# A change to a kernel

A Trainium2 kernel in raw Bass. Each change is traced through the code before it is run; then its result is given, and at the end why.

## The inputs

The reference program's inputs, by name, type and shape:

~~~text
x: float32 [16, 256, 128]
ctx_1024: float32 [16, 1601, 128]
mask_SxS2_ik0: int32 [256, 1601]
mask_BxS2_bk0: bool [16, 1601]
L0_xattn_Wk: float32 [128, 128]
L0_xattn_bk: float32 [128]
L0_xattn_Wq: float32 [128, 128]
L0_xattn_bq: float32 [128]
L0_xattn_Wv: float32 [128, 128]
L0_xattn_bv: float32 [128]
L0_xattn_Wp: float32 [128, 128]
L0_xattn_bp: float32 [128]
L0_ffn_router_w: float32 [128, 16]
L0_ffn_router_b: float32 [16]
L0_ffn_w1: float32 [16, 128, 256]
L0_ffn_b1: float32 [16, 256]
L0_ffn_w2: float32 [16, 256, 128]
L0_ffn_b2: float32 [16, 128]
L1_xattn_ln_x_g: float32 [128]
L1_xattn_ln_x_b: float32 [128]
L1_xattn_ln_l_g: float32 [128]
L1_xattn_ln_l_b: float32 [128]
L1_xattn_q_gamma: float32 [64]
L1_xattn_k_gamma: float32 [64]
L1_xattn_W_q: float32 [128, 128]
L1_xattn_W_kv: float32 [128, 256]
L1_xattn_W_out: float32 [128, 128]
L1_xattn_b_out: float32 [128]
L1_ffn_gate_w: float32 [128, 32]
L1_ffn_shared_gate_w: float32 [128, 256]
L1_ffn_shared_up_w: float32 [128, 256]
L1_ffn_shared_down_w: float32 [256, 128]
L1_ffn_routed_gate_w: float32 [32, 128, 256]
L1_ffn_routed_up_w: float32 [32, 128, 256]
L1_ffn_routed_down_w: float32 [32, 256, 128]
~~~

## The kernel

This version passes the check below. Parts that the changes do not touch are left out, as marked.

~~~python
from contextlib import ExitStack
import concourse.bass as bass
from concourse import mybir
F32 = mybir.dt.float32
BF16 = mybir.dt.bfloat16
I32 = mybir.dt.int32
U32 = mybir.dt.uint32
U8 = mybir.dt.uint8
ALU = mybir.AluOpType
ACT = mybir.ActivationFunctionType
AX = mybir.AxisListType.X
P = 128
B, S, E = 16, 256, 128
QT = S // P
NT = B * QT
KEYS = 1601
W = 512
NW = -(-KEYS // W)
KT = W // P
START = [max(KEYS - W * (NW - w), 0) for w in range(NW)]
FIRST_OWN = KEYS - W * (NW - 1)
# ... lines 22 to 24 left out
EPS = 1e-5
ONE = 1
class Alloc:
# ... lines 28 to 31 left out
        for sem in self.sems:
# ... lines 33 to 38 left out
    def sb(self, name, shape, dt=F32):
        return self.stack.enter_context(self.nc.sbuf_tensor(name, shape, dt))
    def ps(self, name, shape, dt=F32):
        return self.stack.enter_context(self.nc.psum_tensor(name, shape, dt))
    def sem(self, name):
        self.sems.append(self.nc.alloc_semaphore(name))
        return self.sems[-1]
class Awaited:
    def __init__(self, eng, sem, name, step=1):
        self.eng, self.sem, self.step = eng, sem, step
        self.value = eng.alloc_register(name)
        eng.reg_mov(self.value, ONE + step)
    def at(self):
        return self.eng.snap(self.value)
    def wait(self, at=None):
        self.eng.wait_ge(self.sem, self.at() if at is None else at)
        self.eng.reg_add(self.value, self.value, self.step)
class Steps:
    def __init__(self, eng, sem, base=0):
        self.eng, self.sem, self.base, self.n = eng, sem, base, 0
    def mark(self, ins):
        self.n += 1
        ins.then_inc(self.sem, 1)
    def settle(self):
        self.eng.wait_ge(self.sem, self.base + self.n)
# ... lines 64 to 66 left out
        loaded, zeroed, made = a.sem("x_loaded"), a.sem("ident_zeroed"), a.sem("ident_made")
        block = st.enter_context(nc.Block())
        @block.sync
        def _(sp):
            sp.dma_start(x_sb[:], x.rearrange("b (t p) e -> p (b t) e", p=P)).then_inc(loaded, 16)
            sp.wait_ge(loaded, 16)
        @block.gpsimd
        def _(pool):
            pool.memset(ident[:], 0.0).then_inc(zeroed, 1)
            pool.wait_ge(zeroed, 1)
            pool.affine_select(out=ident[:], in_=ident[:], compare_op=ALU.not_equal, fill=1.0, base=0,
                               pattern=[[-1, P]], channel_multiplier=1).then_inc(made, 1)
            pool.wait_ge(made, 1)
# ... lines 80 to 85 left out
        stats = a.sb(tag + "_stats", [P, tiles, 6])
        mv = a.sb(tag + "_mv", [P, tiles, 2])
        var = a.sb(tag + "_var", [P, tiles])
        rstd = a.sb(tag + "_rstd", [P, tiles])
        shift = a.sb(tag + "_shift", [P, tiles])
        expo = a.sb(tag + "_expo", [P, tiles])
        counted, merged, var_ready, root_ready = (a.sem(tag + n) for n in ("_counted", "_merged", "_varr", "_root"))
# ... lines 93 to 97 left out
        block = st.enter_context(nc.Block())
# ... lines 99 to 125 left out
        def _(pool):
            pool.memset(expo[:], -0.5).then_inc(expo_set, 1)
            pool.wait_ge(expo_set, 1)
            for p in range(PARTS):
                of = slice(part * p, part * (p + 1))
                pool.wait_ge(var_ready, p + 1)
                pool.tensor_tensor(rstd[:, of], var[:, of], expo[:, of], ALU.pow).then_inc(root_ready, 1)
# ... lines 133 to 152 left out
            def _(pe):
                for g in range(tiles // 4):
                    pe.wait_ge(normed, 2 * (g + 1))
                    pe.wait_ge(normed_act, 2 * (g + 1))
                    if g >= 2:
                        pe.wait_ge(moved, g - 1)
                    for t in range(4):
                        mm = pe.transpose(pt[g % 2][:, t, :], dst[:, 4 * g + t, :], ident[:])
                    mm.then_inc(turned, 1)
def start_loads(nc, loaded, columns=(), rows=(), others=()):
    with ExitStack() as st:
        block = st.enter_context(nc.Block())
        @block.sync
        def _(sp):
            for src, dst in columns:
                sp.dma_start(dst, src.rearrange("(p o) -> p o", o=1)).then_inc(loaded, 16)
            for src, dst in rows:
                sp.dma_start(dst, src.partition_broadcast(P)).then_inc(loaded, 16)
            for src, dst in others:
                sp.dma_start(dst, src).then_inc(loaded, 16)
    return len(columns) + len(rows) + len(others)
def await_loads(nc, loaded, count):
    with ExitStack() as st:
        block = st.enter_context(nc.Block())
        @block.sync
        def _(sp):
            sp.wait_ge(loaded, 16 * count)
# ... lines 180 to 189 left out
        block = st.enter_context(nc.Block())
# ... lines 191 to 225 left out
        best = a.sb("m_best", [P, QT, NW])
        some = a.sb("m_some", [P, QT])
        need = a.sb("m_need", [P, QT, NW])
        row = a.sb("m_row", [QT * NW, 1])
        turned_sb = a.sb("m_turned_sb", [QT * NW, P])
        line = a.sb("m_line", [1, QT * NW])
# ... lines 232 to 235 left out
        steps, turned, topped, line_ps, masked, keys_ps, keys_sb, rows_sb = (
            a.sem(n) for n in ("m_steps", "m_turn", "m_top", "m_line_ps", "m_masked", "m_keys_ps", "m_keys_sb", "m_rows_sb"))
        block = st.enter_context(nc.Block())
# ... lines 239 to 280 left out
        def _(act):
            for g in range(NW * KT // 2):
                act.wait_ge(keys_ps, g + 1)
                act.activation(maskT[:, g // 2, 2 * (g % 2):2 * (g % 2) + 2, :], pw[g % 2][:],
                               ACT.Copy).then_inc(keys_sb, 1)
                act.activation(mask_bf[:, g % 2, g // 2, :], mneg[:, g % 2, g // 2, :], ACT.Copy).then_inc(rows_sb, 1)
            act.wait_ge(keys_sb, NW * KT // 2)
            act.wait_ge(rows_sb, NW * QT)
# ... lines 289 to 305 left out
HQ = 4 * QT
# ... lines 307 to 312 left out
DV = D0 + 1
# ... lines 314 to 319 left out
    ctx_rows = ctx.rearrange("b k e -> (b k) e")
# ... lines 321 to 324 left out
        parts = a.sb("parts", [P, 2, PARTS0, W], BF16)
        zeros = a.sb("a0_zeros", [P, S])
# ... lines 327 to 351 left out
        sem = {n: a.sem("a0_" + n) for n in (
            "rows_set q_ps q_sb q_split q_stored0 q_stored1 q_stacked k_split k_stored k_stacked "
            "ctx_loaded ctxT_ps ctxT_sb k_ps k_sb v_ps v_sb s_ps s_sb m_ready m_zeroed mask_moved "
            "p_ps p_act diff_ready o_ps o_sb oT_ps acc_done alpha_ready heads_ready headsT_ps headsT_sb "
            "y_ps x_biased x_done dve_steps pool_steps state_ready").split()}
        a.start_at_one()
        block = st.enter_context(nc.Block())
        CHUNKS = NT * P // W
# ... lines 360 to 406 left out
                sp.dma_start(k_parts.rearrange("c p k -> p c k"), parts[:, 0, :, :]).then_inc(sem["k_stored"], 16)
                sp.wait_ge(sem["k_stored"], ONE + (done + 1) * 16)
# ... lines 409 to 439 left out
                pool.wait_ge(sem["k_stored"], ONE + win * 16)
# ... lines 441 to 483 left out
            def turn_context(win):
                pe.wait_ge(sem["ctx_loaded"], ONE + (win + 1) * 16)
                for k in range(KT):
                    mm = pe.transpose(ps_m[:, k * P:(k + 1) * P], ctx_sb[:, k, :], ident[:])
                mm.then_inc(sem["ctxT_ps"], 1)
# ... lines 489 to 579 left out
                                pe.wait_ge(sem["v_sb"], ONE + done + 1)
# ... lines 581 to 595 left out
                            pe.wait_ge(sem["v_sb"], ONE + done + 2)
# ... lines 597 to 607 left out
            pe.wait_ge(sem["v_sb"], ONE + 1)
# ... lines 609 to 636 left out
            def move_context(win):
                act.wait_ge(sem["ctxT_ps"], ONE + win + 1)
                act.wait_ge(sem["v_ps"], ONE + win)
                act.activation(ctxT[:], ps_m[:], ACT.Copy).then_inc(sem["ctxT_sb"], 1)
            def move_keys(win):
                act.wait_ge(sem["k_ps"], ONE + win + 1)
                act.wait_ge(sem["k_split"], ONE + win)
                act.activation(whole[:, 0, :], ps_m[:], ACT.Identity, bias=bk).then_inc(sem["k_sb"], 1)
            def move_values(win, half):
                act.wait_ge(sem["v_ps"], ONE + win + 1)
                act.activation(v[:, half, :, :, 0:D0], ps_m[:].rearrange("p (k h d) -> p k h d", k=KT, d=D0),
                               ACT.Copy).then_inc(sem["v_sb"], 1)
# ... lines 649 to 830 left out
E0, K0, I0 = 16, 4, 256
CH = 512
CT = CH // P
def l0_router(nc, x_sb, xlnT, ident, rw, rb, b2, weight):
    with ExitStack() as st:
# ... lines 836 to 842 left out
        total = a.sb("r_total", [P, NT])
# ... lines 844 to 849 left out
        block = st.enter_context(nc.Block())
# ... lines 851 to 868 left out
        def _(act):
            act.wait_ge(s_centred, 1)
            act.activation(e[:], logits[:], ACT.Exp).then_inc(s_exp, 1)
            for g in range(NT // 4):
                act.wait_ge(s_turn, g + 1)
                act.wait_ge(s_bias, g)
                act.activation(wT[:], ps_w[0:E0, :, :], ACT.Copy).then_inc(s_moved, 1)
        @block.vector
        def _(dve):
# ... lines 878 to 914 left out
            s.settle()
            dve.tensor_tensor(weight[:], e[:], per_tile(total), ALU.mult).then_inc(s_weight, 1)
            for g in range(NT // 4):
                dve.wait_ge(s_bias, g + 1)
# ... lines 919 to 933 stand in the diff
                if not (isinstance(u, int) and u < 2):
                    pe.wait_ge(h_sb, ONE + u * 2 - 2)
                for half in range(2):
                    mm = pe.matmul(ps_h[e % 2][:, half, :], w1[:, e, half * P:(half + 1) * P],
                                   xlnT[:, bass.ds(c * CH, CH)], start=True, stop=True)
                    mm.then_inc(h_ps, 1)
            def down(u, e):
                pe.wait_ge(h_sb, ONE + u * 2 + 2)
                if e >= 2:
                    pe.wait_ge(y_added, ONE + u * CT - CT)
                else:
                    pe.wait_ge(y_added, ONE + u * CT - CT * e)
                for t in range(CT):
                    for half in range(2):
# ... lines 948 to 954 stand in the diff
                    pe.matmul(ps_h[0][:, half, :], w1[:, 0, half * P:(half + 1) * P], xlnT[:, bass.ds(c * CH, CH)],
                              start=True, stop=True).then_inc(h_ps, 1)
                for e in range(E0):
                    if e + 1 < E0:
                        if e == 0:
                            pe.wait_ge(h_sb, ONE + u0 * 2)
                            for half in range(2):
                                pe.matmul(ps_h[1][:, half, :], w1[:, 1, half * P:(half + 1) * P],
                                          xlnT[:, bass.ds(c * CH, CH)], start=True, stop=True).then_inc(h_ps, 1)
# ... lines 964 to 972 stand in the diff
                        act.wait_ge(y_ps, ONE + u - 1)
                    else:
                        act.wait_ge(y_ps, ONE + u - e)
                    for half in range(2):
# ... lines 977 to 985 stand in the diff
                    if e:
                        dve.wait_ge(y_added, ONE + u * CT)
                    for t in range(CT):
                        x_t = x_sb[:, bass.ds(c * CT + t, 1), :].rearrange("p o e -> p (o e)")
# ... lines 990 to 1042 stand in the diff
    NORMS = 2 if latents else 1
    HALVES = range(2)
    with ExitStack() as st:
        a = Alloc(nc, st)
        rows = a.sb(tag + "rows", [P, 2, GT, E]) if context else None
        stats = a.sb(tag + "stats", [P, 2, GT, 6])
        mv = a.sb(tag + "mv", [P, 2, GT, 2])
        var = a.sb(tag + "var", [P, 2, GT])
        rstd = a.sb(tag + "rstd", [P, 2, GT])
        off = a.sb(tag + "off", [P, 2, GT])
        expo = a.sb(tag + "expo", [P, NORMS * GT * H1])
        xn = a.sb(tag + "xn", [P, 2, GT, E])
        xnT = a.sb(tag + "xnT", [P, 2, GT * P])
        sq = a.sb(tag + "sq", [P, 2, NORMS, GT, E])
        ms = a.sb(tag + "ms", [P, 2, NORMS * GT * H1])
        rms = a.sb(tag + "rms", [P, 2, NORMS * GT * H1])
        normed_rows = a.sb(tag + "nr", [P, 2, NORMS, GT, E])
        if context:
            kT_out = a.sb(tag + "kT_out", [P, 2, GT * P])
            v_out = a.sb(tag + "v_out", [P, 2, GT, E])
        ps_x, ps_k, ps_v = ([a.ps(f"{tag}ps_{n}{h}", [P, GT, P]) for h in HALVES] for n in "xkv")
        ps_q = [a.ps(f"{tag}ps_q{h}", [P, GT, P]) for h in HALVES] if latents else None
        ps_kq = [ps_k, ps_q]
        sem = [{n: a.sem(f"{tag}{n}{h}") for n in (
            "loaded stats_ready var_ready rstd_ready xn_ready xnT_ps xnT_sb kv_ps sq_sb v_sb ms_ready rms_ready "
            "nr_ready nT_ps nT_sb k_stored v_stored").split()} for h in HALVES]
        expo_set, steps = a.sem(tag + "expo_set"), a.sem(tag + "steps")
        a.start_at_one()
        block = st.enter_context(nc.Block())
        counts = {}
        def each(eng, body):
            if latents:
                with eng.Fori(0, NT // GT // 2) as g:
                    body(g, g, 0)
                return
            n = counts[eng] = eng.alloc_register(tag + "n")
            eng.reg_mov(n, 0)
# ... lines 1080 to 1087 stand in the diff
                return
            ctx_rows = context[0].rearrange("b k e -> (b k) e")
            def body(done, g, w):
                for h in HALVES:
                    at = sp.snap((g * 2 + h) * KEYS + START[w])
                    sp.wait_ge(sem[h]["xn_ready"], ONE + done)
                    sp.dma_start(rows[:, h, :, :], ctx_rows[bass.ds(at, W), :].rearrange(
                        "(t p) e -> p t e", p=P)).then_inc(sem[h]["loaded"], 16)
            each(sp, body)
        @block.gpsimd
        def _(pool):
            pool.memset(expo[:], -0.5).then_inc(expo_set, 1)
            pool.wait_ge(expo_set, ONE + 1)
            def body(done, g, w):
                for h in HALVES:
                    pool.wait_ge(sem[h]["var_ready"], ONE + done + 1)
                    pool.tensor_tensor(rstd[:, h, :], var[:, h, :], expo[:, 0:GT],
                                       ALU.pow).then_inc(sem[h]["rstd_ready"], 1)
                for h in HALVES:
                    pool.wait_ge(sem[h]["ms_ready"], ONE + done + 1)
                    pool.tensor_tensor(rms[:, h, :], ms[:, h, :], expo[:], ALU.pow).then_inc(sem[h]["rms_ready"], 1)
            each(pool, body)
            if context:
                for h in HALVES:
                    pool.wait_ge(sem[h]["v_stored"], ONE + pool.snap(counts[pool]) * 16)
                    pool.wait_ge(sem[h]["k_stored"], ONE + pool.snap(counts[pool]) * 16)
        @block.tensor
        def _(pe):
            def body(done, g, w):
                for h in HALVES:
                    pe.wait_ge(sem[h]["xn_ready"], ONE + done + 1)
                    for i in range(GT):
                        mm = pe.transpose(ps_x[h][:, i, :], xn[:, h, i, :], ident[:])
                    mm.then_inc(sem[h]["xnT_ps"], 1)
                for h in HALVES:
                    pe.wait_ge(sem[h]["xnT_sb"], ONE + done + 1)
                    pe.wait_ge(sem[h]["nT_sb"], ONE + done)
                    pe.wait_ge(sem[h]["v_sb"], ONE + done)
# ... lines 1126 to 1131 left out
                    mm.then_inc(sem[h]["kv_ps"], 1)
                for h in HALVES:
                    pe.wait_ge(sem[h]["nr_ready"], ONE + done + 1)
# ... lines 1135 to 1137 left out
                    mm.then_inc(sem[h]["nT_ps"], 1)
# ... lines 1139 to 1143 left out
                    act.wait_ge(sem[h]["xnT_ps"], ONE + done + 1)
                    act.activation(xnT[:, h, :], ps_x[h][:].rearrange("p t q -> p (t q)"), ACT.Identity,
                                   bias=shift[:], scale=gain[:]).then_inc(sem[h]["xnT_sb"], 1)
                for h in HALVES:
                    act.wait_ge(sem[h]["kv_ps"], ONE + done + 1)
# ... lines 1149 to 1151 left out
                    mm.then_inc(sem[h]["sq_sb"], 1)
                for h in HALVES:
                    if context:
                        act.wait_ge(sem[h]["v_stored"], ONE + done * 16)
# ... lines 1156 to 1158 left out
                    act.activation(v_to, ps_v[h][:], ACT.Copy).then_inc(sem[h]["v_sb"], 1)
# ... lines 1160 to 1162 left out
                        act.wait_ge(sem[h]["nT_ps"], ONE + done + 1)
                        act.wait_ge(sem[h]["k_stored"], ONE + done * 16)
                        act.activation(kT_out[:, h, :], ps_k[h][:].rearrange("p t q -> p (t q)"), ACT.Copy,
                                       scale=gk[:]).then_inc(sem[h]["nT_sb"], 1)
                        act.wait_ge(sem[h]["v_sb"], ONE + done + 1)
                        act.dma_start(context[3][bass.ds(at, 1), w, :, :].rearrange("o p c -> (o p) c"),
                                      v_out[:, h, :, :].rearrange("p t e -> p (t e)")).then_inc(sem[h]["v_stored"], 16)
                        act.wait_ge(sem[h]["nT_sb"], ONE + done + 1)
                        act.dma_start(context[2][bass.ds(at, 1), w, :, :].rearrange("o p c -> (o p) c"),
                                      kT_out[:, h, :]).then_inc(sem[h]["k_stored"], 16)
                    else:
                        act.wait_ge(sem[h]["nT_ps"], ONE + done + 1)
# ... lines 1175 to 1178 left out
                                       scale=latents[2][:]).then_inc(sem[h]["nT_sb"], 1)
# ... lines 1180 to 1184 left out
            stats_in = [Awaited(dve, sem[h]["stats_ready"], f"{tag}stats_at{h}") for h in HALVES]
# ... lines 1186 to 1194 left out
                        dve.wait_ge(sem[h]["loaded"], ONE + (done + 1) * 16)
                    for i in range(GT):
                        ins = dve.bn_stats(stats[:, h, i, :], row(h, i))
                    ins.then_inc(sem[h]["stats_ready"], 1)
# ... lines 1199 to 1203 left out
                                      ALU.add).then_inc(sem[h]["var_ready"], 1)
                for h in HALVES:
                    dve.wait_ge(sem[h]["rstd_ready"], ONE + done + 1)
# ... lines 1207 to 1209 left out
                    dve.wait_ge(sem[h]["xnT_ps"], ONE + done)
# ... lines 1211 to 1213 left out
                    ins.then_inc(sem[h]["xn_ready"], 1)
                for h in HALVES:
                    dve.wait_ge(sem[h]["sq_sb"], ONE + done + 1)
# ... lines 1217 to 1220 left out
                                      ALU.max).then_inc(sem[h]["ms_ready"], 1)
# ... lines 1222 to 1233 left out
def l1_attention(nc, x_sb, ident, flags, mask, qT, klT, vl, kT_dram, v_dram, wout, bout, probsT):
    mask_flat = mask.rearrange("b k -> (b k)")
    PT = 2 * QT
# ... lines 1237 to 1357 left out
                def window(w):
                    win = pe.snap(m)
                    pe.wait_ge(sem["k_loaded"], ONE + (win + 1) * 32)
                    pe.wait_ge(sem["v_loaded"], ONE + (win + 1) * 32)
                    source(pe.snap(n), half, KT, lambda c: kT[:, c, :], lambda c, k, h: v[:, c, k, h * D1:(h + 1) * D1])
                    pe.reg_add(n, n, 1)
                    pe.reg_add(m, m, 1)
# ... lines 1365 to 1394 left out
            def window(w):
                source(act.snap(n), KT)
                act.reg_add(n, n, 1)
# ... lines 1398 to 1521 left out
TP = -(-TILES // 2)
SLOTS = 2 * TP * P
def l1_route(nc, xln, xlnT, gate, position, expert_of, n_tiles):
    with ExitStack() as st:
# ... lines 1526 to 1552 left out
        def _(pool):
            pool.iota(num[:], [[1, E1]], base=0, channel_multiplier=0).then_inc(consts, 1)
            pool.iota(tile_num[:], [[1, 2 * TP]], base=0, channel_multiplier=0).then_inc(consts, 1)
            pool.memset(ones[:], 1.0).then_inc(consts, 1)
            pool.memset(below[:], 1.0).then_inc(consts, 1)
            pool.wait_ge(consts, 4)
            pool.affine_select(out=below[:], in_=below[:], compare_op=ALU.is_gt, fill=0.0, base=0,
                               pattern=[[1, P]], channel_multiplier=-1).then_inc(consts, 1)
# ... lines 1561 to 1574 left out
        def _(act):
            act.wait_ge(best_ready, 1)
            act.activation(score[:], best[:], ACT.Sigmoid).then_inc(scored, 1)
        @block.vector
        def _(dve):
# ... lines 1580 to 1622 left out
            step, at = 1, 0
            while step < E1:
# ... lines 1625 to 1627 left out
                at, step = 1 - at, step * 2
# ... lines 1629 to 1640 left out
            s.mark(dve.tensor_tensor(before[cur][:], before[cur][:], size[:].unsqueeze(1).broadcast_to(full), ALU.add))
            s.settle()
            s.mark(dve.tensor_tensor(before[cur][:], before[cur][:], hot[:], ALU.mult))
            s.settle()
            s.mark(dve.tensor_reduce(slot[:], before[cur][:], AX, ALU.add))
# ... lines 1646 to 1667 stand in the diff
        a = Alloc(nc, st)
        act_g = a.sb("s_act_g", [P, 2, CH])
        hid = a.sb("s_hid", [P, 2, CH])
        ps_g = a.ps("s_ps_g", [P, 2, CH])
        ps_u = a.ps("s_ps_u", [P, 2, CH])
        ps_y = [a.ps(f"s_ps_y{i}", [P, CT, E]) for i in range(1)]
        g_ps, u_ps, g_sb, hid_ready, y_ps, y_added = (a.sem("s_" + n) for n in "g_ps u_ps g_sb hid y_ps y_added".split())
        a.start_at_one()
        block = st.enter_context(nc.Block())
        CHUNKS = NT * P // CH
        @block.gpsimd
        def _(pool):
            pool.wait_ge(cleared, 16 * n_cleared)
            for t in range(NT):
                pool.indirect_dma_start(sorted_x, bass.IndirectOffsetOnAxis(ap=position[:, t:t + 1], axis=0),
                                        xln[:, t, :], None).then_inc(sent, 16)
            pool.wait_ge(sent, 16 * NT)
        @block.tensor
        def _(pe):
            with pe.Fori(0, CHUNKS) as c:
                for bank, off, free, seen in ((ps_g, 0, g_sb, g_ps), (ps_u, I1, hid_ready, u_ps)):
                    pe.wait_ge(free, ONE + c * 2)
                    for half in range(2):
                        pe.matmul(bank[:, half, :], wgu[:, off + half * P:off + (half + 1) * P],
                                  xlnT[:, bass.ds(c * CH, CH)], start=True, stop=True).then_inc(seen, 1)
                pe.wait_ge(hid_ready, ONE + c * 2 + 2)
                pe.wait_ge(y_added, ONE + c)
# ... lines 1695 to 1700 left out
        def _(act):
            with act.Fori(0, CHUNKS) as c:
                for half in range(2):
                    act.wait_ge(g_ps, ONE + c * 2 + half + 1)
                    act.wait_ge(hid_ready, ONE + c * 2)
                    act.activation(act_g[:, half, :], ps_g[:, half, :], ACT.Silu).then_inc(g_sb, 1)
# ... lines 1707 to 1817 left out
        def _(act):
            def up(i, half):
                act.wait_ge(sem["gu_ps"], ONE + i + 1)
                if not first(i):
                    act.wait_ge(sem["hid_ready"], ONE + i - 1)
                act.activation(act_g[:, half, :, :], ps_gu[half][:, :, 0:I1], ACT.Silu).then_inc(sem["act_ready"], 1)
            def down(i, half):
                act.wait_ge(sem["hidT_ps"], ONE + i + 1)
                act.activation(hidT[:, half, :, :, :], ps_h[:], ACT.Copy).then_inc(sem["hidT_sb"], 1)
            pipeline(act, (0, down), (1, up))
# ... lines 1828 to 1846 left out
        def _(pool):
            count = pool.value_load(n_tiles[0:1, 0:1], min_val=NT, max_val=TILES)
            pool.wait_ge(sem["stored0"], ONE + (count + 3) // 4 * 16)
            pool.wait_ge(sem["stored1"], ONE + (count + 1) // 4 * 16)
# ... lines 1851 to 1859 left out
        def _(pool):
            for t in range(NT):
                pool.indirect_dma_start(got[:, t, :], None, sorted_y, bass.IndirectOffsetOnAxis(
                    ap=position[:, t:t + 1], axis=0)).then_inc(fetched[t // per], 16)
        @block.vector
        def _(dve):
            for g in range(GROUPS):
                dve.wait_ge(fetched[g], 16 * per)
                part = slice(g * per, (g + 1) * per)
                dve.tensor_tensor(x_sb[:, part, :], x_sb[:, part, :], got[:, part, :], ALU.add).then_inc(added, 1)
        @block.sync
        def _(sp):
            for g in range(GROUPS):
                sp.wait_ge(added, g + 1)
                part = slice(g * per, (g + 1) * per)
                sp.dma_start(out.rearrange("b (t p) e -> p (b t) e", p=P)[:, part, :],
                             x_sb[:, part, :]).then_inc(stored, 16)
            sp.wait_ge(stored, 16 * GROUPS)
# ... lines 1878 to 1888 left out
        def _(dve):
            dve.tensor_scalar(column, column, factor, None, ALU.mult).then_inc(done, 1)
            dve.wait_ge(done, 1)
def build_program(nc, d, out):
    flag_scratch = nc.dram_tensor("flag_scratch", (B, NW), F32, kind="Internal").ap()
    kT_scratch = nc.dram_tensor("kT_scratch", (B, NW, P, W), F32, kind="Internal").ap()
    v_scratch = nc.dram_tensor("v_scratch", (B, NW, P, W), F32, kind="Internal").ap()
    sorted_x = nc.dram_tensor("sorted_x", (SLOTS, E), F32, kind="Internal").ap()
    sorted_y = nc.dram_tensor("sorted_y", (SLOTS, E), F32, kind="Internal").ap()
    q_parts = nc.dram_tensor("q_parts", (B, PARTS0, P, S), BF16, kind="Internal").ap()
    k_parts = nc.dram_tensor("k_parts", (3, P, W), BF16, kind="Internal").ap()
    with ExitStack() as whole:
        keep = Alloc(nc, whole)
        x_sb = keep.sb("x_sb", [P, NT, E])
# ... lines 1903 to 1905 left out
        with ExitStack() as st:
            a = Alloc(nc, st)
            xlnT = a.sb("xlnT0", [P, NT * P])
            mask_bf = a.sb("mask_bf", [P, QT, NW, W], BF16)
            flags = a.sb("flags0", [1, 2 * NW], I32)
# ... lines 1911 to 1915 left out
            with ExitStack() as early:
# ... lines 1917 to 1919 left out
                raw_mask, raw_weights = e.sb("raw_mask", [P, QT, KEYS], I32), e.sb("raw_weights", [P, 4, P])
                weights_loaded, mask_loaded = e.sem("weights_loaded"), e.sem("mask_loaded")
                n_weights = start_loads(
                    nc, weights_loaded, columns=[(d["L0_xattn_bv"], bv[:])],
                    rows=[(d["L0_xattn_bp"], bp[:])],
# ... lines 1925 to 1932 left out
            l0_attention(nc, x_sb, xlnT, xln[:], mask_bf, maskT, flags, ident, ident_bf, d["ctx_1024"],
                         (wqT, wkT, wvT, wpT, bqk[:, 0:1], bqk[:, 1:2]), bias_row, q_parts, k_parts)
        small = Alloc(nc, whole)
        ctx_gain, ctx_shift, lat_gain, lat_shift, gq, gk = (
            small.sb("a1" + n, [P, 1]) for n in "ctx_gain ctx_shift lat_gain lat_shift gq gk".split())
# ... lines 1938 to 1944 stand in the diff
            xlnT = a.sb("xlnT1", [P, NT * P])
            rw, rb = a.sb("rw", [P, E0]), a.sb("rb", [P, E0])
# ... lines 1947 to 1952 stand in the diff
            with nc.allow_non_contiguous_dma(reason="biases by feature, 16 KB in all"):
                n_experts = start_loads(nc, experts_loaded, others=[
                    (d["L0_ffn_w1"].rearrange("e h i -> h e i"), w1[:]),
                    (d["L0_ffn_w2"].rearrange("e (t p) h -> p e t h", p=P), w2[:]),
                    (d["L0_ffn_b1"].rearrange("e (t p) -> p e t", p=P), b1[:])])
                n_small = start_loads(nc, small_loaded, columns=[
                    (d["L1_xattn_ln_x_g"], ctx_gain[:]), (d["L1_xattn_ln_x_b"], ctx_shift[:]),
                    (d["L1_xattn_ln_l_g"], lat_gain[:]), (d["L1_xattn_ln_l_b"], lat_shift[:]),
                    (d["L1_xattn_k_gamma"], gk[0:D1, :]), (d["L1_xattn_k_gamma"], gk[D1:, :]),
                    (d["L1_xattn_q_gamma"], gq[0:D1, :]), (d["L1_xattn_q_gamma"], gq[D1:, :])],
                    rows=[(d["L1_xattn_b_out"], bout[:])],
# ... lines 1964 to 1985 stand in the diff
            l1_project(nc, "l_", ident, lat_gain, lat_shift, wkv, gk, latents=(xln, wq, gq, qT, klT, vl))
            l1_attention(nc, x_sb, ident, flags, d["mask_BxS2_bk0"], qT, klT, vl, kT_scratch, v_scratch, wout, bout,
                         xln[:].rearrange("p (c j k) q -> p c j k q", c=2, j=PAIRS))
        with ExitStack() as st:
            a = Alloc(nc, st)
            xlnT = a.sb("xlnT3", [P, NT * P])
# ... lines 1992 to 2002 left out
            await_loads(nc, wgu_loaded, n_wgu)
            await_loads(nc, wd_loaded, n_wd)
# ... lines 2005 to 2021 left out
~~~

## The check

Each version is built for the chip and then run in the instruction-level simulator with its race detector on. The run must end, and the outputs must be finite and agree with the reference within bounds. A version can fail by a data race, a semaphore race, a deadlock, NaN or inf, wrong values, a read of memory that it has not written, or a refusal by the build. The simulator fills memory that was never written with NaN and refuses most reads of bytes that still belong to an earlier tile. The race detector takes semaphore waits and drains, with what follows from them, as order. Queue order serves between TensorE's matmuls and transposes, except in the row-tile case below; on another engine it does not order a compute instruction's write after an earlier compute instruction's read, whatever the distance. It also counts as data races, when nothing orders them, two engines on one PSUM bank and 32-partition quadrant, reads included; two matmuls from different row tiles of one tiling mode into one bank and quadrant; and two Pool instructions in which different Q7 cores both read or both write the same 16 partitions, the cores being counted from each operand's start partition. A wait on an engine's compute instruction covers its earlier compute instructions. Most reads of SBUF or PSUM bytes last written under another tensor's name are refused, padding included.

## Change 1, to the kernel above

~~~diff
--- before.py
+++ after.py
@@ -919,15 +919,78 @@
                 dve.tensor_tensor(x_sb[:, 4 * g:4 * g + 4, :], x_sb[:, 4 * g:4 * g + 4, :], ps_b[:],
                                   ALU.add).then_inc(s_added, 1)
             dve.wait_ge(s_added, NT // 4)
-def l0_experts(nc, x_sb, xlnT, w1, b1, w2, weight):
+H1, D1 = 2, 64
+PAIRS = H1 * QT
+RMS_EPS = 1e-8
+SCALE1 = float(D1) ** -0.5
+GT = 4
+LK = S // P
+def l0_experts(nc, x_sb, xlnT, w1, b1, w2, weight, ident, ctx, gain, shift, wkv, gk, kT_dram, v_dram, raw_mask,
+               flag_scratch, flags, tables, cleared):
+    LASTW = NW - 1
+    NORM_WAYS = GT * H1
+    ctx_rows = ctx.rearrange("b k e -> (b k) e")
     with ExitStack() as st:
         a = Alloc(nc, st)
         hid = a.sb("e_hid", [P, 2, 2, CH])
+        zeros = a.sb("e_zeros", [P, 8, E])
+        rows = a.sb("e_rows", [P, 2, GT, E])
+        stats, mv = a.sb("e_stats", [P, GT, 6]), a.sb("e_mv", [P, GT, 2])
+        var, rstd, off = (a.sb("e_" + n, [P, GT]) for n in "var rstd off".split())
+        expo = a.sb("e_expo", [P, NORM_WAYS])
+        xn, xnT = a.sb("e_xn", [P, GT, E]), a.sb("e_xnT", [P, GT * P])
+        sq = a.sb("e_sq", [P, GT, E])
+        ms, rms = a.sb("e_ms", [P, NORM_WAYS]), a.sb("e_rms", [P, NORM_WAYS])
+        normed_rows = a.sb("e_nr", [P, GT, E])
+        kT_out, v_out = a.sb("e_kT_out", [P, 2, GT * P]), a.sb("e_v_out", [P, 2, GT, E])
+        best, seen = a.sb("f_best", [B, NW]), a.sb("f_seen", [B, NW])
+        line = a.sb("f_line", [1, B * NW])
+        bits = a.sb("f_bits", [1, NW, B // 2])
+        word = a.sb("f_word", [1, B // 2 + 1])
         ps_h = [a.ps(f"e_ps_h{i}", [P, 2, CH]) for i in range(2)]
         ps_y = [a.ps(f"e_ps_y{i}", [P, CT, E]) for i in range(2)]
+        ps_xv, ps_k = a.ps("e_ps_xv", [P, GT, P]), a.ps("e_ps_k", [P, GT, P])
         h_ps, h_sb, y_ps, y_added = (a.sem("e_" + n) for n in "h_ps h_sb y_ps y_added".split())
+        c_sem = {n: a.sem("ec_" + n) for n in (
+            "loaded0 loaded1 stats_ready var_ready rstd_ready xn_ready xnT_ps xnT_sb kv_ps sq_sb v_sb ms_ready "
+            "rms_ready nr_ready nT_ps nT_sb k_stored0 k_stored1 v_stored0 v_stored1 consts").split()}
+        f_steps, f_stored, f_loaded, c_steps = (a.sem(n) for n in "f_steps f_stored f_loaded ec_steps".split())
         a.start_at_one()
         block = st.enter_context(nc.Block())
+        CHUNKS = NT * P // CH
+        PER = E0 // 2
+        spots = lambda e: (e // PER, e % PER)
+        @block.sync
+        def _(sp):
+            sp.wait_ge(f_steps, ONE + 2 * NW)
+            sp.dma_start(flag_scratch, seen[:]).then_inc(f_stored, 16)
+            sp.wait_ge(f_stored, ONE + 16)
+            sp.dma_start(line[:], flag_scratch.rearrange("b w -> (b w)").unsqueeze(0)).then_inc(f_loaded, 16)
+            sp.wait_ge(c_sem["consts"], ONE + 2)
+            with sp.Fori(0, CHUNKS) as c:
+                for half in range(2):
+                    at = sp.snap((c * 2 + half) * KEYS + START[LASTW])
+                    sp.wait_ge(c_sem["xn_ready"], ONE + c * 2 + half - 1)
+                    sp.dma_start(rows[:, half, :, :], ctx_rows[bass.ds(at, W), :].rearrange(
+                        "(t p) e -> p t e", p=P)).then_inc(c_sem[f"loaded{half}"], 16)
+                    row = sp.snap(c * (8 * P))
+                    sp.dma_start(tables[half][bass.ds(row, 8 * P), :].rearrange("(p t) e -> p t e", p=P),
+                                 zeros[:]).then_inc(cleared, 16)
+            sp.wait_ge(cleared, 16 * CHUNKS * len(tables))
+            for half in range(2):
+                sp.wait_ge(c_sem[f"v_stored{half}"], ONE + CHUNKS * 16)
+                sp.wait_ge(c_sem[f"k_stored{half}"], ONE + CHUNKS * 16)
+        @block.gpsimd
+        def _(pool):
+            pool.memset(expo[:], -0.5).then_inc(c_sem["consts"], 1)
+            pool.wait_ge(c_sem["consts"], ONE + 1)
+            pool.memset(zeros[:], 0.0).then_inc(c_sem["consts"], 1)
+            pool.wait_ge(c_sem["consts"], ONE + 2)
+            with pool.Fori(0, B) as i:
+                pool.wait_ge(c_sem["var_ready"], ONE + i + 1)
+                pool.tensor_tensor(rstd[:], var[:], expo[:, 0:GT], ALU.pow).then_inc(c_sem["rstd_ready"], 1)
+                pool.wait_ge(c_sem["ms_ready"], ONE + i + 1)
+                pool.tensor_tensor(rms[:], ms[:], expo[:], ALU.pow).then_inc(c_sem["rms_ready"], 1)
         @block.tensor
         def _(pe):
             def up(u, c, e):
@@ -948,7 +1011,25 @@
                         mm = pe.matmul(ps_y[e % 2][:, t, :], hid[:, e % 2, half, t * P:(t + 1) * P], w2[:, e, half, :],
                                        start=(half == 0), stop=(half == 1))
                 mm.then_inc(y_ps, 1)
-            with pe.Fori(0, NT * P // CH) as c:
+            def turn_context(i):
+                pe.wait_ge(c_sem["xn_ready"], ONE + i + 1)
+                pe.wait_ge(c_sem["v_sb"], ONE + i)
+                for t in range(GT):
+                    mm = pe.transpose(ps_xv[:, t, :], xn[:, t, :], ident[:])
+                mm.then_inc(c_sem["xnT_ps"], 1)
+            def project_context(i):
+                pe.wait_ge(c_sem["xnT_sb"], ONE + i + 1)
+                pe.wait_ge(c_sem["nT_sb"], ONE + i)
+                for bank, weights in ((ps_k, wkv[:, 0:E]), (ps_xv, wkv[:, E:])):
+                    for t in range(GT):
+                        mm = pe.matmul(bank[:, t, :], xnT[:, t * P:(t + 1) * P], weights, start=True, stop=True)
+                mm.then_inc(c_sem["kv_ps"], 1)
+            def turn_keys(i):
+                pe.wait_ge(c_sem["nr_ready"], ONE + i + 1)
+                for t in range(GT):
+                    mm = pe.transpose(ps_k[:, t, :], normed_rows[:, t, :], ident[:])
+                mm.then_inc(c_sem["nT_ps"], 1)
+            with pe.Fori(0, CHUNKS) as c:
                 u0 = c * E0
                 for half in range(2):
                     pe.wait_ge(h_sb, ONE + u0 * 2)
@@ -964,9 +1045,42 @@
                         else:
                             up(u0 + e + 1, c, e + 1)
                     down(u0 + e, e)
+                    half, spot = spots(e)
+                    if spot == 2:
+                        turn_context(c * 2 + half)
+                    if spot == 3:
+                        project_context(c * 2 + half)
+                    if spot == 6:
+                        turn_keys(c * 2 + half)
         @block.scalar
         def _(act):
-            with act.Fori(0, NT * P // CH) as c:
+            def move_context(i):
+                act.wait_ge(c_sem["xnT_ps"], ONE + i + 1)
+                act.activation(xnT[:], ps_xv[:].rearrange("p t q -> p (t q)"), ACT.Identity, bias=shift[:],
+                               scale=gain[:]).then_inc(c_sem["xnT_sb"], 1)
+            def square_keys(i):
+                act.wait_ge(c_sem["kv_ps"], ONE + i + 1)
+                act.wait_ge(c_sem["ms_ready"], ONE + i)
+                act.activation(sq[:], ps_k[:], ACT.Square).then_inc(c_sem["sq_sb"], 1)
+            def move_values(i, c, half):
+                act.wait_ge(c_sem[f"v_stored{half}"], ONE + c * 16)
+                act.activation(v_out[:, half, :, :], ps_xv[:], ACT.Copy).then_inc(c_sem["v_sb"], 1)
+            def store_values(i, half):
+                at = act.snap(i)
+                act.wait_ge(c_sem["v_sb"], ONE + i + 1)
+                act.dma_start(v_dram[bass.ds(at, 1), LASTW, :, :].rearrange("o p c -> (o p) c"),
+                              v_out[:, half, :, :].rearrange("p t e -> p (t e)")).then_inc(c_sem[f"v_stored{half}"], 16)
+            def move_keys(i, c, half):
+                act.wait_ge(c_sem["nT_ps"], ONE + i + 1)
+                act.wait_ge(c_sem[f"k_stored{half}"], ONE + c * 16)
+                act.activation(kT_out[:, half, :], ps_k[:].rearrange("p t q -> p (t q)"), ACT.Copy,
+                               scale=gk[:]).then_inc(c_sem["nT_sb"], 1)
+            def store_keys(i, half):
+                at = act.snap(i)
+                act.wait_ge(c_sem["nT_sb"], ONE + i + 1)
+                act.dma_start(kT_dram[bass.ds(at, 1), LASTW, :, :].rearrange("o p c -> (o p) c"),
+                              kT_out[:, half, :]).then_inc(c_sem[f"k_stored{half}"], 16)
+            with act.Fori(0, CHUNKS) as c:
                 for e in range(E0):
                     u = c * E0 + e
                     if e >= 2:
@@ -977,9 +1091,70 @@
                         act.wait_ge(h_ps, ONE + u * 2 + half + 1)
                         act.activation(hid[:, e % 2, half, :], ps_h[e % 2][:, half, :], ACT.Gelu,
                                        bias=b1[:, e, half:half + 1]).then_inc(h_sb, 1)
+                    half, spot = spots(e)
+                    i = c * 2 + half
+                    if spot == 3:
+                        move_context(i)
+                    if spot == 4:
+                        square_keys(i)
+                        move_values(i, c, half)
+                    if spot == 5:
+                        store_values(i, half)
+                    if spot == 7:
+                        move_keys(i, c, half)
+                        store_keys(i, half)
         @block.vector
         def _(dve):
-            with dve.Fori(0, NT * P // CH) as c:
+            total = dve.alloc_register("ec_steps_at")
+            stats_in = Awaited(dve, c_sem["stats_ready"], "ec_stats_at")
+            f = Steps(dve, f_steps, ONE)
+            for w in range(NW):
+                own = FIRST_OWN if w == 0 else W
+                f.mark(dve.tensor_reduce(best[:, w:w + 1], raw_mask[:, START[w]:START[w] + own], AX, ALU.max))
+            f.settle()
+            for w in range(NW):
+                f.mark(dve.tensor_scalar(seen[:, w:w + 1], best[:, w:w + 1], 0.0, float(2 ** w), ALU.not_equal,
+                                         ALU.mult))
+            dve.reg_mov(total, ONE)
+            def row_stats(i, c, half):
+                s = Steps(dve, c_steps, dve.snap(total))
+                at = stats_in.at()
+                dve.wait_ge(c_sem[f"loaded{half}"], ONE + (c + 1) * 16)
+                for t in range(GT):
+                    ins = dve.bn_stats(stats[:, t, :], rows[:, half, t, :])
+                ins.then_inc(c_sem["stats_ready"], 1)
+                stats_in.wait(at)
+                for t in range(GT):
+                    s.mark(dve.bn_aggr(mv[:, t, :], stats[:, t, :]))
+                s.settle()
+                dve.tensor_scalar(var[:], mv[:, :, 1], EPS, None, ALU.add).then_inc(c_sem["var_ready"], 1)
+                dve.reg_add(total, total, s.n)
+            def norm_rows(i, half):
+                s = Steps(dve, c_steps, dve.snap(total))
+                dve.wait_ge(c_sem["rstd_ready"], ONE + i + 1)
+                s.mark(dve.scalar_tensor_tensor(off[:], mv[:, :, 0], -1.0, rstd[:], ALU.mult, ALU.mult))
+                s.settle()
+                dve.wait_ge(c_sem["xnT_ps"], ONE + i)
+                for t in range(GT):
+                    ins = dve.tensor_scalar(xn[:, t, :], rows[:, half, t, :], rstd[:, t:t + 1], off[:, t:t + 1],
+                                            ALU.mult, ALU.add)
+                ins.then_inc(c_sem["xn_ready"], 1)
+                dve.reg_add(total, total, s.n)
+            def mean_squares(i):
+                s = Steps(dve, c_steps, dve.snap(total))
+                dve.wait_ge(c_sem["sq_sb"], ONE + i + 1)
+                s.mark(dve.tensor_reduce(ms[:], sq[:].rearrange("p t (h d) -> p (t h) d", d=D1), AX, ALU.add))
+                s.settle()
+                dve.tensor_scalar(ms[:], ms[:], 1.0 / D1, RMS_EPS ** 2, ALU.mult, ALU.max).then_inc(
+                    c_sem["ms_ready"], 1)
+                dve.reg_add(total, total, s.n)
+            def norm_keys(i):
+                dve.wait_ge(c_sem["rms_ready"], ONE + i + 1)
+                by_head = rms[:].rearrange("p (t h) -> p t h", h=H1).unsqueeze(3).broadcast_to([P, GT, H1, D1])
+                dve.tensor_tensor(normed_rows[:].rearrange("p t (h d) -> p t h d", d=D1),
+                                  ps_k[:].rearrange("p t (h d) -> p t h d", d=D1), by_head,
+                                  ALU.mult).then_inc(c_sem["nr_ready"], 1)
+            with dve.Fori(0, CHUNKS) as c:
                 for e in range(E0):
                     u = c * E0 + e
                     dve.wait_ge(y_ps, ONE + u + 1)
@@ -990,53 +1165,28 @@
                         w_t = weight[:, bass.ds(c * CT + t, 1), e:e + 1].rearrange("p o e -> p (o e)")
                         dve.scalar_tensor_tensor(x_t, ps_y[e % 2][:, t, :], w_t, x_t, ALU.mult,
                                                  ALU.add).then_inc(y_added, 1)
-            dve.wait_ge(y_added, ONE + NT * P // CH * E0 * CT)
-H1, D1 = 2, 64
-PAIRS = H1 * QT
-RMS_EPS = 1e-8
-SCALE1 = float(D1) ** -0.5
-GT = 4
-LK = S // P
-def l1_flags(nc, mask, scratch, flags):
-    with ExitStack() as st:
-        a = Alloc(nc, st)
-        raw = a.sb("f_raw", [B, KEYS], U8)
-        best = a.sb("f_best", [B, NW])
-        seen = a.sb("f_seen", [B, NW])
-        line = a.sb("f_line", [1, B * NW])
-        bits = a.sb("f_bits", [1, B // 2, NW])
-        word = a.sb("f_word", [1, B // 2])
-        loaded, steps, stored, done = a.sem("f_loaded"), a.sem("f_steps"), a.sem("f_stored"), a.sem("f_done")
-        block = st.enter_context(nc.Block())
-        @block.sync
-        def _(sp):
-            sp.dma_start(raw[:], mask).then_inc(loaded, 16)
-            sp.wait_ge(steps, 2 * NW)
-            sp.dma_start(scratch, seen[:]).then_inc(stored, 16)
-            sp.wait_ge(stored, 16)
-            sp.dma_start(line[:], scratch.rearrange("b w -> (b w)").unsqueeze(0)).then_inc(done, 16)
-            sp.wait_ge(done, 16)
-        @block.vector
-        def _(dve):
-            s = Steps(dve, steps)
-            dve.wait_ge(loaded, 16)
-            for w in range(NW):
-                own = FIRST_OWN if w == 0 else W
-                s.mark(dve.tensor_reduce(best[:, w:w + 1], raw[:, START[w]:START[w] + own], AX, ALU.max))
-            s.settle()
-            for w in range(NW):
-                s.mark(dve.tensor_scalar(seen[:, w:w + 1], best[:, w:w + 1], 0.0, float(2 ** w), ALU.not_equal,
-                                         ALU.mult))
-            dve.wait_ge(done, 16)
-            s.mark(dve.tensor_reduce(bits[:], line[:].rearrange("o (g b w) -> o g w b", b=2, w=NW), AX, ALU.max))
-            s.settle()
-            s.mark(dve.tensor_reduce(word[:], bits[:], AX, ALU.add))
-            s.settle()
-            s.mark(dve.tensor_copy(flags[:], word[:]))
-            s.settle()
-def each_live_window(eng, flags, g, body):
+                    half, spot = spots(e)
+                    i = c * 2 + half
+                    if spot == 0:
+                        row_stats(i, c, half)
+                    if spot == 1:
+                        norm_rows(i, half)
+                    if spot == 4:
+                        mean_squares(i)
+                    if spot == 5:
+                        norm_keys(i)
+            dve.wait_ge(y_added, ONE + CHUNKS * E0 * CT)
+            dve.wait_ge(f_loaded, ONE + 16)
+            f.mark(dve.tensor_reduce(bits[:].rearrange("o w g -> o g w"), line[:].rearrange("o (g b w) -> o g w b", b=2, w=NW), AX, ALU.max))
+            f.settle()
+            f.mark(dve.tensor_reduce(word[:, 0:B // 2], bits[:].rearrange("o w g -> o g w"), AX, ALU.add))
+            f.mark(dve.tensor_reduce(word[:, B // 2:], bits[:, 0:LASTW, :].rearrange("o w g -> o (w g)"), AX, ALU.max))
+            f.settle()
+            f.mark(dve.tensor_copy(flags[:], word[:]))
+            f.settle()
+def each_live_window(eng, flags, g, body, windows=NW):
     word = eng.value_load(flags[0:1, bass.ds(g, 1)], min_val=0, max_val=2 ** NW - 1)
-    for w in range(NW):
+    for w in range(windows):
         with eng.If((word & 2 ** w) != 0):
             body(w)
 def l1_project(nc, tag, ident, gain, shift, wkv, gk, latents=None, context=None):
@@ -1080,8 +1230,10 @@
             def window(g, w):
                 body(eng.snap(n), g, w)
                 eng.reg_add(n, n, 1)
-            with eng.Fori(0, B // 2) as g:
-                each_live_window(eng, context[1], g, lambda w: window(g, w))
+            some = eng.value_load(context[1][0:1, B // 2:B // 2 + 1], min_val=0, max_val=2 ** NW - 1)
+            with eng.If(some != 0):
+                with eng.Fori(0, B // 2) as g:
+                    each_live_window(eng, context[1], g, lambda w: window(g, w), NW - 1)
         @block.sync
         def _(sp):
             if latents:
@@ -1646,22 +1798,6 @@
             s.settle()
             s.mark(dve.tensor_copy(position[:], slot[:]))
             s.settle()
-def start_clearing(nc, zeros, tables, cleared):
-    with ExitStack() as st:
-        zero_ready = Alloc(nc, st).sem("z_ready")
-        block = st.enter_context(nc.Block())
-        parts = SLOTS // P // 8
-        @block.vector
-        def _(dve):
-            dve.memset(zeros[:], 0.0).then_inc(zero_ready, 1)
-        @block.sync
-        def _(sp):
-            sp.wait_ge(zero_ready, 1)
-            for i in range(parts):
-                for table in tables:
-                    sp.dma_start(table[i * 8 * P:(i + 1) * 8 * P, :].rearrange("(p t) e -> p t e", p=P),
-                                 zeros[:]).then_inc(cleared, 16)
-    return parts * len(tables)
 def l1_shared(nc, x_sb, xlnT, wgu, wd, xln, position, sorted_x, cleared, n_cleared):
     with ExitStack() as st:
         sent = Alloc(nc, st).sem("z_sent")
@@ -1938,7 +2074,8 @@
         wq, wkv, wout, bout = (small.sb(n, [P, c]) for n, c in (("wq", E), ("wkv", 2 * E), ("wout", E), ("bout", E)))
         gate, shared_gu = small.sb("gate", [P, E1]), small.sb("shared_gu", [P, 2 * I1])
         shared_d = small.sb("shared_d", [P, 2, E])
-        flags = small.sb("flags1", [1, B // 2], I32)
+        flags = small.sb("flags1", [1, B // 2 + 1], I32)
+        cleared = small.sem("cleared")
         small_loaded = small.sem("small_loaded")
         with ExitStack() as st:
             a = Alloc(nc, st)
@@ -1947,6 +2084,7 @@
             w1, w2 = a.sb("w1", [P, E0, I0]), a.sb("w2", [P, E0, 2, E])
             b1, b2 = a.sb("b1", [P, E0, 2]), a.sb("b2", [E0, E])
             weight = a.sb("weight", [P, NT, E0])
+            live_mask = a.sb("live_mask", [B, KEYS], U8)
             router_loaded, experts_loaded = a.sem("router_loaded"), a.sem("experts_loaded")
             n_router = start_loads(nc, router_loaded, rows=[(d["L0_ffn_router_b"], rb[:])], others=[
                 (d["L0_ffn_router_w"], rw[:]), (d["L0_ffn_b2"], b2[:])])
@@ -1964,22 +2102,22 @@
                     others=[(d["L1_xattn_W_q"], wq[:]), (d["L1_xattn_W_kv"], wkv[:]), (d["L1_xattn_W_out"], wout[:]),
                             (d["L1_ffn_gate_w"], gate[:]), (d["L1_ffn_shared_gate_w"], shared_gu[:, 0:I1]),
                             (d["L1_ffn_shared_up_w"], shared_gu[:, I1:]),
-                            (d["L1_ffn_shared_down_w"].rearrange("(t p) h -> p t h", p=P), shared_d[:])])
+                            (d["L1_ffn_shared_down_w"].rearrange("(t p) h -> p t h", p=P), shared_d[:]),
+                            (d["mask_BxS2_bk0"], live_mask[:])])
             layer_norm(nc, "ln1", x_sb, xln, NT, xlnT, ident)
             await_loads(nc, router_loaded, n_router)
             l0_router(nc, x_sb, xlnT, ident, rw, rb, b2, weight)
             await_loads(nc, experts_loaded, n_experts)
-            l0_experts(nc, x_sb, xlnT, w1, b1, w2, weight)
+            await_loads(nc, small_loaded, n_small)
+            l0_experts(nc, x_sb, xlnT, w1, b1, w2, weight, ident, d["ctx_1024"], ctx_gain, ctx_shift, wkv, gk,
+                       kT_scratch, v_scratch, live_mask, flag_scratch, flags, (sorted_x, sorted_y), cleared)
         large = Alloc(nc, whole)
-        zeros = large.sb("zeros", [P, 8, E])
-        wgu_loaded, wd_loaded, cleared = (large.sem(n) for n in ("wgu_loaded", "wd_loaded", "cleared"))
-        n_cleared = start_clearing(nc, zeros, (sorted_x, sorted_y), cleared)
+        wgu_loaded, wd_loaded = (large.sem(n) for n in ("wgu_loaded", "wd_loaded"))
+        n_cleared = 2 * SLOTS // (8 * P)
         with ExitStack() as st:
             a = Alloc(nc, st)
             qT, klT, vl = a.sb("qT1", [P, NT * P]), a.sb("klT", [P, NT * P]), a.sb("vl", [P, NT, E])
-            await_loads(nc, small_loaded, n_small)
             scale_column(nc, gq[:], SCALE1)
-            l1_flags(nc, d["mask_BxS2_bk0"], flag_scratch, flags)
             l1_project(nc, "c_", ident, ctx_gain, ctx_shift, wkv, gk,
                        context=(d["ctx_1024"], flags, kT_scratch, v_scratch))
             layer_norm(nc, "ln2", x_sb, xln, NT)
~~~

### Trace

1. The hunks in order.
 - `l0_experts` gains arguments, SBUF buffers (`e_zeros`, `e_rows`, `e_xn`, `f_*` and others), PSUM `ps_xv` and `ps_k`, the `c_sem` and `f_*` semaphores, and new sync and gpsimd programs.
 - PE gains `turn_context` (spot 2), `project_context` (3) and `turn_keys` (6).
 - ACT gains `move_context` (3), `square_keys` and `move_values` (4), `store_values` (5), `move_keys` and `store_keys` (7).
 - DVE gains the flag reduction, `row_stats` (0), `norm_rows` (1), `mean_squares` (4) and `norm_keys` (5). `l1_flags` is removed.
 - `each` gains an outer `If` on a ninth flag and runs `NW - 1` windows.
 - `start_clearing` is removed. `cleared` moves to `small`, `live_mask` is added, and `await_loads(small_loaded)` moves earlier.

2. Space. `ps_h` is two tensors of 2*512*4 = 4 KiB, so four banks. `ps_y` takes two, `ps_xv` and `ps_k` one each: eight of eight. `l1_project` with latents also fills eight, so no outer tensor holds a bank. SBUF growth is about 30 KiB on `xlnT1`, `w1`, `w2` (16 KiB each), `x_sb` and similar. The visible sum is near 125 KiB of roughly 208. `live_mask` is 1601 bytes per partition, an odd size followed by fp32 tensors; `f_raw` then `f_best` in the old code had the same shape and order, and that version built.

3. Constants. NW = 4, START = 0, 65, 577, 1089, CHUNKS = 4096/512 = 8 and PER = 8. Hence i = c*2 + half runs over 0..15, which matches `pool.Fori(0, B)`. The last row load starts at 15*1601+1089 and ends at 25616 = 16*1601, in bounds.

4. Loads. `rows[half]` at i must follow `norm_rows(i-2)`: the wait is `ONE + c*2 + half - 1`, meaning i-1 increments of `xn_ready`, exactly through i-2. At i=2 that is value 2, the increment of i=0. At i=0 the value is 0, met at once. It is the one new wait whose value reaches 0; its meaning is sound, and the Trainium skill does not say otherwise. Each `loadedN` has one DMA in flight, since the next on that half follows a DVE instruction that waited for the previous one.

5. Can DVE overwrite something still in use? `mv(i)` follows the var read of i-1 through `var_ready`, Pool, and the `rstd_ready` wait, and the `off` read through `settle`. `off(i)` against the xn reads of i-1: `stats_in.wait(at)` waits on a later DVE instruction and covers them. `stats` is settled by the `bn_aggr` marks. `rstd(i)` on Pool waits for `var_ready(i)`, later on DVE than those xn instructions. `xn(i)` waits for `xnT_ps >= ONE + i`, the transposes of i-1. All ordered.

6. The step counts: `row_stats` adds 4, `norm_rows` 1, `mean_squares` 1, with `total` starting at ONE. At i=1 the base is ONE+6, and six increments have happened. The last total is ONE+96. `Awaited` starts at ONE+1 and adds one per context, matching one `stats_ready` per i.

7. `ps_xv` is used twice per context. The transpose waits for `v_sb >= ONE + i`, the last value copy. `project_context` waits for `xnT_sb >= ONE + i + 1`, so ACT has finished reading. `move_values` runs after `square_keys` waited for `kv_ps`, set by the last matmul over both banks. Between these, PE writes only `ps_h`, `ps_y` and `ps_k`.

8. `ps_k`: `project_context` waits for `nT_sb >= ONE + i`, the previous key copy. ACT squares it, and DVE reads it in `norm_keys` only after `rms_ready`, which needs `ms_ready`, which needs `sq_sb`; ACT and DVE therefore do not meet on the bank. `turn_keys` waits for `nr_ready`. ACT then waits for `nT_ps`. Each matmul has start and stop set, so the bank-wide clearing of written bits that the Trainium skill's PSUM page describes harms no open sum.

9. Remaining buffers. `xnT(i)` follows PE's `project_context(i-1)`, which precedes the transpose behind `xnT_ps(i)`. `sq(i)` waits for `ms_ready >= ONE + i`. `normed_rows(i)` has no direct PE wait; is `turn_keys(i-1)` finished? The chain rms_ready, ms_ready, sq_sb, kv_ps(i) reaches a PE instruction after it. `ms` follows the `rms_ready` wait of the previous context, and `rms` follows `ms_ready(i)`, after the earlier `norm_keys`. `v_out` and `kT_out` wait for `c*16` completions of their own half.

10. Deadlock. PE at e=2 issues up(3), down(2), then waits for `xn_ready`, which DVE gives at e=1 after down(1). ACT at e=3 finishes its Gelu before waiting for the transpose, so down(3) is not held. Project at e=3 waits for that ACT copy. ACT e=4 has up(4) already issued, then waits for project. down(4) needs only Gelu 4; down(5) needs the DVE adds through u=3. DVE mean_squares needs ACT e=4. `turn_keys` at e=6 needs DVE e=5, fed by down(5). ACT e=7 runs its Gelu before `nT_ps`, so up(8) and down(7) proceed. For c=1 every wait on i-1 is already behind; c=7 is the same. No cycle forms.

11. Flags. `small_loaded`, including `live_mask`, is awaited before `l0_experts`. Four reductions settle, then four scalings; sync waits for ONE+8, stores `seen`, waits, and loads `line`. At the end DVE waits for `f_loaded`, settles `bits`, fills word[0:8] with the sum over w and word[8] with the maximum over windows 0..2, then settles and copies. All nine words have a writer. A zero ninth word means that no group has a live window below 3, so skipping the loop is exact, and `counts` of 0 makes the closing store waits ONE.

12. Values. Window 3 is written for all sixteen batches as `[i, LASTW]`, with the layout used in `l1_project`, and with `ctx_gain`, `ctx_shift`, `wkv` and `gk` loaded beforehand. Sync waits for 8*16 on each store semaphore before the block ends. `1/D1`, the maximum with `RMS_EPS ** 2`, and the power -0.5 form the key norm.

13. Clearing. Sync writes c*1024 .. +1024 of each table, 8192 rows each, and waits for 256. `n_cleared = 2 * SLOTS // (8 * P)` agrees when SLOTS = 8192. TILES and E1 are defined in left-out lines, so that equality is not visible. `zeros` is filled before the `consts >= ONE + 2` wait passes. `cleared` starts at 0 and its waits carry no ONE, which is consistent. The old wait inside `start_clearing` went with its own buffer.

14. No fault is established. The riskiest new access is the reuse of `ps_xv` for transposes and values, closed by `pe.wait_ge(c_sem["v_sb"], ONE + i)` and the `xnT_sb` wait. Residual doubt lies in the hidden SLOTS value and the zero-valued register wait. The forecast is a pass.

Verdict before the run: it passes the check (chance of passing: 70 in 100).

### Result

The version passed the check.

## Why change 1 passed

A near version failed with a data race:

~~~text
RaceCondition: Single-core race (core 0)
WRITE(l_sq) without proper synchronization with prior op READ(e_zeros) that updates cleared to 256, but this WRITE only waited on cleared >= 240 since its last clear or decrement (152 increments before that are not counted). The prior op is SDMA packets on HWDGE queue of SP (qSPDynamicHW) engines 0,1,2,3,4,5,6,7,8,9,10,11,12,13,14,15 (#291 on engine 0).
[cut]
~~~

From that version to this one (the hunks that bear on the fault; 3 others are left out):

~~~diff
--- before.py
+++ after.py
@@ -977,4 +977,5 @@
                     sp.dma_start(tables[half][bass.ds(row, 8 * P), :].rearrange("(p t) e -> p t e", p=P),
                                  zeros[:]).then_inc(cleared, 16)
+            sp.wait_ge(cleared, 16 * CHUNKS * len(tables))
             for half in range(2):
                 sp.wait_ge(c_sem[f"v_stored{half}"], ONE + CHUNKS * 16)
~~~

The easiest place to break is the life of `zeros`. It used to come from `large`, held under `whole`. It is now `e_zeros`, made inside `l0_experts`, whose `ExitStack` releases it on return, when sync's clearing DMAs may still be reading it unless something waits for them.

What keeps this right is `sp.wait_ge(cleared, 16 * CHUNKS * len(tables))`. Eight trips with two tables give sixteen DMAs, and 16 * 8 * 2 = 256. The block therefore cannot end before every read of `zeros` has landed.

The near version lacks that line. Its message names READ(`e_zeros`), which brings `cleared` to 256, against WRITE(`l_sq`), which had waited only for 240. The last clearing DMA was unordered with a later tensor placed on the same bytes. `l_sq` is `sq` in the `l1_project` call tagged `l_`. The wait on `cleared` in `l1_shared` comes after that call, too late to help.

The scope comes from the code and the pair from the message. The Trainium skill's DMA page adds that only the full completion count shows that a DMA has finished. The near version's other differences are in the hunks left out above, as not bearing on the fault.

On a chip. No chip run of this version is shown, and a pass in the simulator leaves that open.

The trace in hindsight. The forecast was right, but the trace passed by the decisive risk. Step 13 counted "waits for 256" correctly, yet never said that this wait lets the bytes of `zeros` be reused; step 14 named `ps_xv` as the riskiest access.

Step 10 is false in "down(4) needs only Gelu 4". `down` at u = 4 also waits for `y_added` at ONE + 12, the adds through u = 2; no cycle follows. Step 2's growth of "about 30 KiB" recounts to about 26: 24 KiB in the eight large new buffers, plus `live_mask` and small ones.

The pass settles, for the simulator, the doubt over the zero-valued wait. It also agrees with SLOTS = 8192, which rested on left-out lines.

To carry over. When a buffer that a DMA reads moves into a shorter-lived scope, check that a wait in the scope, or at least one before its bytes are reused, covers that DMA's full completion count, not only that a later consumer of the DMA's output waits for it.
